# A change to a kernel

A Trainium2 kernel in Tile for eight cores. Each change is traced through the code before it is run; then its result is given, and at the end why.

## The inputs

From the reference program:

~~~python
kernel_name = 'mk_conv_preact_d2_conv_nchw512_33f758'
~~~

The reference program's inputs, by name, type and shape, before any split over the cores:

~~~text
x: bfloat16 [16, 512, 64, 64]
L0_conv_W: bfloat16 [512, 537]
L0_conv_bias: bfloat16 [512]
L1_conv_w1: bfloat16 [32, 512]
L1_conv_b1: bfloat16 [32]
L1_conv_w2: bfloat16 [512, 32]
L1_conv_b2: bfloat16 [512]
~~~

## The kernel

This version passes the check below.

~~~python
import numpy as np
import ml_dtypes
from concourse import mybir
from concourse.libnrt import get_dma_mask_from_physical, logical_to_physical_core_id
from concourse.libnrt import PhysicalAddress
from contextlib import ExitStack
import concourse.bass as bass
BF = mybir.dt.bfloat16
F32 = mybir.dt.float32
ET = mybir.EngineType
OP = mybir.AluOpType
AF = mybir.ActivationFunctionType
NEG = -3.0e38
Q = 1024
def input_shard_spec():
    return {"x": (("core_a", "core_b", "hbm"), None, None, None)}
def selectors():
    sel = np.zeros((128, 32 * 25 + 103), np.float32)
    for pr in range(2):
        for pc in range(16):
            for di in range(5):
                for dj in range(5):
                    sel[(pr + di) * 20 + pc + dj, (pr * 16 + pc) * 25 + di * 5 + dj] = 1.0
    return sel
def kernel(tc, ins, outs):
    nc = tc.nc
    x, out = ins["x"], outs[0]
    W, bias = ins["L0_conv_W"], ins["L0_conv_bias"]
    w1, b1, w2, b2 = ins["L1_conv_w1"], ins["L1_conv_b1"], ins["L1_conv_w2"], ins["L1_conv_b2"]
    xv = x.rearrange("b (c p) h w -> b c p (h w)", p=128)
    ov = out.rearrange("b (c p) h w -> b c p (h w)", p=128)
    oall = out.rearrange("(s b) (c p) h w -> b c p s (h w)", b=2, p=128)
    sel_h = nc.inline_tensor(selectors().astype(ml_dtypes.bfloat16))
    id_np = np.eye(128, dtype=np.float32)
    id_h = nc.inline_tensor(id_np.astype(ml_dtypes.bfloat16))
    grp_np = np.kron(np.eye(8, dtype=np.float32), np.full((16, 16), 1.0 / 16, np.float32))
    grp_h = nc.inline_tensor(grp_np)
    io_h = nc.inline_tensor(np.broadcast_to(np.arange(7, dtype=np.float32), (128, 4, 7)).copy())
    ones_np = np.zeros((128, 128), np.float32)
    ones_np[:25] = 1.0
    ones_h = nc.inline_tensor(ones_np.astype(ml_dtypes.bfloat16))
    with ExitStack() as es:
        cst = es.enter_context(tc.sbuf_pool(name="cst", bufs=1))
        big = es.enter_context(tc.sbuf_pool(name="big", bufs=1))
        xp = es.enter_context(tc.sbuf_pool(name="xp", bufs=7))
        wk = es.enter_context(tc.sbuf_pool(name="wk", bufs=2))
        sm = es.enter_context(tc.sbuf_pool(name="sm", bufs=2))
        dr = es.enter_context(tc.tile_pool(name="dr", bufs=8, space=bass.MemoryType.DRAM))
        psA = es.enter_context(tc.psum_pool(name="psA", bufs=4))
        psB = es.enter_context(tc.psum_pool(name="psB", bufs=4))
        fes = ExitStack()
        fx = fes.enter_context(tc.sbuf_pool(name="fx", bufs=1))
        fw = fes.enter_context(tc.sbuf_pool(name="fw", bufs=2))
        def ps(shape=(128, 512), dt=F32):
            return psA.tile(list(shape), dt, name="ps", tag="ps")
        def psb(shape=(128, 512)):
            return psB.tile(list(shape), F32, name="cb", tag="cb")
        xt = {}
        def load_x(b, cs=range(4)):
            for c in cs:
                t = xp.tile([128, 4096], BF, name="xt", tag="xt")
                eng = nc.sync if c % 2 == 0 or b else nc.scalar
                eng.dma_start(out=t[:], in_=xv[b, c])
                xt[b, c] = t
        nc.scalar.preload_act_table_set("natural_log_exp_and_others")
        load_x(0)
        ident = cst.tile([128, 128], BF, name="ident")
        nc.sync.dma_start(out=ident[:], in_=id_h[:])
        grp = cst.tile([128, 128], F32, name="grp")
        nc.sync.dma_start(out=grp[:], in_=grp_h[:])
        sel = fx.tile([128, 903], BF, name="sel")
        nc.sync.dma_start(out=sel[:], in_=sel_h[:])
        kio = cst.tile([128, 4, 7], F32, name="kio")
        nc.scalar.dma_start(out=kio[:], in_=io_h[:])
        small = cst.tile([128, 8], BF, name="small")
        nc.gpsimd.dma_start(out=small[:, 0:4], in_=bias.rearrange("(c p) -> p c", p=128))
        nc.gpsimd.dma_start(out=small[:, 4:8], in_=b2.rearrange("(c p) -> p c", p=128))
        b1r = cst.tile([32, 1], BF, name="b1r")
        nc.gpsimd.dma_start(out=b1r[:], in_=b1.rearrange("(e o) -> e o", o=1))
        bb = cst.tile([128, 8], F32, name="bb")
        nc.vector.tensor_copy(out=bb[:], in_=small[:])
        b1f = cst.tile([32, 1], F32, name="b1f")
        nc.vector.tensor_copy(out=b1f[:], in_=b1r[:])
        eps6 = cst.tile([128, 1], F32, name="eps6")
        nc.vector.memset(eps6[:], 1e-6)
        eps5 = cst.tile([128, 1], F32, name="eps5")
        nc.vector.memset(eps5[:], 1e-5)
        ones = cst.tile([128, 128], BF, name="ones")
        nc.sync.dma_start(out=ones[:], in_=ones_h[:])
        gt = fx.tile([128, 21760 + 16], BF, name="gt")
        nc.gpsimd.memset(gt[:, 21760:21776], 0.0)
        gf = gt[:, 0:21760]
        g = gf.rearrange("p (c C r w) -> p c C r w", c=4, C=4, r=68)
        nc.gpsimd.memset(g[:, :, :, 0:2, :], 0.0)
        nc.gpsimd.memset(g[:, :, :, 66:68, :], 0.0)
        nc.gpsimd.memset(g[:, :, 0, 2:66, 0:2], 0.0)
        nc.gpsimd.memset(g[:, :, 3, 2:66, 18:20], 0.0)
        P = []
        for k in range(1, 7):
            p_t = big.tile([128, 64, 66], BF, name=f"P{k}")
            nc.gpsimd.memset(p_t[:, :, 0:1], NEG)
            nc.gpsimd.memset(p_t[:, :, 65:66], NEG)
            P.append(p_t)
        HA = big.tile([128, 66, 64], BF, name="HA")
        nc.gpsimd.memset(HA[:, 0:1, :], NEG)
        nc.gpsimd.memset(HA[:, 65:66, :], NEG)
        HB = big.tile([128, 65, 64], BF, name="HB")
        nc.gpsimd.memset(HB[:, 0:1, :], NEG)
        nc.gpsimd.memset(HB[:, 64:65, :], NEG)
        wraw = HB[:].rearrange("p a b -> p (a b)")[:, 64:64 + 2148].rearrange("p (o c) -> p o c", o=4)
        nc.scalar.dma_start(out=wraw, in_=W.rearrange("(o p) c -> p o c", p=128))
        HAf = HA[:].rearrange("p a b -> p (a b)")
        w1r = HAf[0:32, 64:576]
        nc.gpsimd.dma_start(out=w1r, in_=w1[:, :])
        w2r = HAf[:, 1024:1152].rearrange("p (c e) -> p c e", c=4)
        nc.gpsimd.dma_start(out=w2r, in_=w2.rearrange("(c p) e -> p c e", p=128))
        gsn = fx.tile([128, 64, 64], BF, name="gsn")
        WT = fx.tile([128, 4, 512], BF, name="WT")
        W25 = fx.tile([128, 512], BF, name="W25")
        nc.vector.memset(W25[:], 0.0)
        w1T = cst.tile([128, 4, 32], F32, name="w1T")
        w2T = cst.tile([32, 512], F32, name="w2T")
        for k in range(4):
            pt = ps((128, 512), BF)
            for o in range(4):
                nc.tensor.transpose(pt[:, o * 128:(o + 1) * 128], wraw[:, o, k * 128:(k + 1) * 128], ident[:])
            nc.scalar.copy(out=WT[:, k, :], in_=pt[:])
        pt = ps((128, 512), BF)
        for o in range(4):
            nc.tensor.transpose(pt[0:25, o * 128:(o + 1) * 128], wraw[:, o, 512:537], ident[:])
        nc.scalar.copy(out=W25[0:25, :], in_=pt[0:25, :])
        pt = ps((128, 512), BF)
        for k in range(4):
            nc.tensor.transpose(pt[:, k * 32:(k + 1) * 32], w1r[:, k * 128:(k + 1) * 128], ident[0:32, 0:32])
        nc.scalar.copy(out=w1T[:], in_=pt[:, 0:128].rearrange("p (k e) -> p k e", k=4))
        pt = ps((128, 512), BF)
        for k in range(4):
            nc.tensor.transpose(pt[0:32, k * 128:(k + 1) * 128], w2r[:, k, :], ident[:])
        nc.scalar.copy(out=w2T[:], in_=pt[0:32, :])
        def group_stats(me, tag):
            pg = ps((128, 8))
            nc.tensor.matmul(pg[:], lhsT=grp[:], rhs=me[:].rearrange("p c t -> p (c t)"), start=True, stop=True)
            gm = sm.tile([128, 4, 2], F32, name="gm" + tag)
            nc.vector.tensor_copy(out=gm[:], in_=pg[:].rearrange("p (c t) -> p c t", t=2))
            r = sm.tile([128, 4], F32, name="r" + tag)
            nc.vector.tensor_tensor(out=r[:], in0=gm[:, :, 0], in1=gm[:, :, 0], op=OP.mult)
            nc.vector.tensor_tensor(out=r[:], in0=gm[:, :, 1], in1=r[:], op=OP.subtract)
            nc.scalar.activation(out=r[:], in_=r[:], func=AF.Ln, bias=eps5[:])
            nc.scalar.activation(out=r[:], in_=r[:], func=AF.Exp, scale=-0.5)
            return gm, r
        mes = {}
        def stats(b, cs=range(4)):
            if b not in mes:
                mes[b] = sm.tile([128, 4, 2], F32, name="me")
            me = mes[b]
            for c in cs:
                if b == 0 and c < 3:
                    st = sm.tile([128, 8, 6], F32, name="st")
                    for i in range(8):
                        nc.vector.bn_stats(out=st[:, i, :], in_=xt[b, c][:, i * 512:(i + 1) * 512])
                    nc.vector.bn_aggr(out=me[:, c, :], in_=st[:].rearrange("p a b -> p (a b)"))
                    sq1 = sm.tile([128, 1], F32, name="sq1")
                    nc.vector.tensor_tensor(out=sq1[:], in0=me[:, c, 0:1], in1=me[:, c, 0:1], op=OP.mult)
                    nc.vector.tensor_tensor(out=me[:, c, 1:2], in0=me[:, c, 1:2], in1=sq1[:], op=OP.add)
                else:
                    ac = sm.tile([128, 2, 4], F32, name="ac")
                    for i in range(4):
                        jk = fw.tile([128, 1024], BF, name="v")
                        nc.scalar.activation(out=jk[:], in_=xt[b, c][:, i * 1024:(i + 1) * 1024], func=AF.Copy, accum_out=ac[:, 0, i:i + 1])
                        jk = fw.tile([128, 1024], BF, name="v")
                        nc.scalar.activation(out=jk[:], in_=xt[b, c][:, i * 1024:(i + 1) * 1024], func=AF.Square, accum_out=ac[:, 1, i:i + 1])
                    nc.vector.tensor_reduce(out=me[:, c, :], in_=ac[:], op=OP.add, axis=mybir.AxisListType.X)
                    nc.vector.tensor_scalar(out=me[:, c, :], in0=me[:, c, :], scalar1=1.0 / 4096, scalar2=None, op0=OP.mult)
        def front(b):
            me = mes[b]
            gm, r = group_stats(me, "a")
            nb = sm.tile([128, 4], F32, name="nb")
            nc.vector.scalar_tensor_tensor(out=nb[:], in0=gm[:, :, 0], scalar=-1.0, in1=r[:], op0=OP.mult, op1=OP.mult)
            for c in range(4):
                x3 = xt[b, c][:].rearrange("p (h w) -> p h w", h=64)
                for C in range(4):
                    lo, hi = max(0, 16 * C - 2), min(64, 16 * C + 18)
                    o0 = lo - (16 * C - 2)
                    if b == 1 or c == 3:
                        nc.scalar.activation(out=g[:, c, C, 2:66, o0:o0 + hi - lo], in_=x3[:, :, lo:hi], func=AF.Identity,
                                             bias=nb[:, c:c + 1], scale=r[:, c:c + 1])
                        continue
                    nc.vector.tensor_scalar(out=g[:, c, C, 2:66, o0:o0 + hi - lo], in0=x3[:, :, lo:hi],
                                            scalar1=gm[:, c, 0:1], scalar2=r[:, c:c + 1], op0=OP.subtract, op1=OP.mult)
            gview = gsn[:].rearrange("p (R pr) (C pc) -> p pr pc R C", pr=2, pc=16)
            for h in range(2):
                T = fw.tile([128, 64, 32], BF, name="T")
                for j in range(4):
                    pt = psb() if b == 0 else ps()
                    for i in range(16):
                        R, C = h * 16 + j * 4 + i // 4, i % 4
                        for c in range(4):
                            nc.tensor.matmul(pt[:, i * 32:(i + 1) * 32], lhsT=gt[:, ((c * 4 + C) * 68 + 2 * R) * 20:((c * 4 + C) * 68 + 2 * R) * 20 + 128],
                                             rhs=g[:, c, C, 2 * R + 2:2 * R + 4, 2:18], start=(c == 0), stop=(c == 3))
                    nc.scalar.copy(out=T[:, j * 16:(j + 1) * 16, :], in_=pt[:].rearrange("p (a b) -> p a b", a=16))
                for j in range(4):
                    ph = psA.tile([128, 8, 64], F32, name="ph", tag="ps")
                    for i in range(8):
                        nc.tensor.matmul(ph[:, i, :], lhsT=sel[:, (j * 8 + i) * 25:(j * 8 + i) * 25 + 128], rhs=T[:, :, j * 8 + i], start=True, stop=True)
                    sq = fw.tile([128, 512], BF, name="sq", bufs=1)
                    nc.scalar.activation(out=sq[:], in_=ph[:].rearrange("p a b -> p (a b)"), func=AF.Square)
                    pn = ps()
                    nc.tensor.matmul(pn[:], lhsT=ones[:], rhs=sq[:], start=True, stop=True)
                    nrm = fw.tile([128, 512], F32, name="nrm")
                    nc.scalar.activation(out=pn[:], in_=pn[:], func=AF.Ln, bias=eps6[:])
                    nc.scalar.activation(out=nrm[:], in_=pn[:], func=AF.Exp, scale=-0.5)
                    nc.vector.tensor_tensor(out=gview[:, j // 2, 8 * (j % 2):8 * (j % 2) + 8, 16 * h:16 * h + 16, :],
                                            in0=ph[:].rearrange("p a (R C) -> p a R C", R=16),
                                            in1=nrm[:].rearrange("p (a R C) -> p a R C", a=8, R=16), op=OP.mult)
            me2 = sm.tile([128, 4, 2], F32, name="me2")
            for o in range(4):
                osl = slice(o * 128, (o + 1) * 128)
                a1 = sm.tile([128, 8], F32, name="a1")
                a2 = sm.tile([128, 4], F32, name="a2")
                y = xt[b, o]
                for t2 in range(4):
                    v = fw.tile([128, 1024], BF, name="v")
                    for tt in range(2):
                        t = t2 * 2 + tt
                        pm = ps()
                        for k in range(4):
                            nc.tensor.matmul(pm[:], lhsT=WT[:, k, osl], rhs=g[:, k, :, 2 + 8 * t:10 + 8 * t, 2:18].rearrange("p C r c -> p r C c"), start=(k == 0), stop=False)
                        nc.tensor.matmul(pm[:], lhsT=W25[:, osl], rhs=gsn[:, 8 * t:8 * t + 8, :], start=False, stop=True)
                        nc.scalar.activation(out=v[:, tt * 512:(tt + 1) * 512], in_=pm[:], func=AF.Relu, bias=bb[:, o:o + 1], accum_out=a1[:, t:t + 1])
                    ysl = y[:, t2 * 1024:(t2 + 1) * 1024]
                    nc.vector.tensor_tensor(out=ysl, in0=ysl, in1=v[:], op=OP.add)
                    nc.scalar.activation(out=v[:], in_=ysl, func=AF.Square, accum_out=a2[:, t2:t2 + 1])
                nc.vector.tensor_reduce(out=me2[:, o, 0:1], in_=a1[:], op=OP.add, axis=mybir.AxisListType.X)
                nc.vector.tensor_reduce(out=me2[:, o, 1:2], in_=a2[:], op=OP.add, axis=mybir.AxisListType.X)
            nc.vector.tensor_scalar(out=me2[:], in0=me2[:], scalar1=1.0 / 4096, scalar2=None, op0=OP.mult)
            nc.vector.tensor_tensor(out=me2[:, :, 0], in0=me2[:, :, 0], in1=me[:, :, 0], op=OP.add)
            gm2, r2 = group_stats(me2, "b")
            gap = sm.tile([128, 4], F32, name="gap")
            nc.vector.tensor_tensor(out=gap[:], in0=me2[:, :, 0], in1=gm2[:, :, 0], op=OP.subtract)
            nc.vector.tensor_tensor(out=gap[:], in0=gap[:], in1=r2[:], op=OP.mult)
            ph1 = ps((32, 1))
            for c in range(4):
                nc.tensor.matmul(ph1[:], lhsT=w1T[:, c, :], rhs=gap[:, c:c + 1], start=(c == 0), stop=(c == 3))
            hm = sm.tile([32, 1], F32, name="hm")
            nc.scalar.activation(out=hm[:], in_=ph1[:], func=AF.Relu, bias=b1f[:])
            ph2 = ps((128, 4))
            for c in range(4):
                nc.tensor.matmul(ph2[:, c:c + 1], lhsT=w2T[:, c * 128:(c + 1) * 128], rhs=hm[:], start=True, stop=True)
            s = sm.tile([128, 4], F32, name="s")
            nc.vector.tensor_tensor(out=s[:], in0=ph2[:], in1=bb[:, 4:8], op=OP.add)
            nc.vector.tensor_scalar(out=s[:], in0=s[:], scalar1=0.0, scalar2=None, op0=OP.max)
            qf = sm.tile([128, 4], F32, name="qf")
            ge = sm.tile([128, 4, 5], F32, name="ge")
            nc.vector.tensor_tensor(out=ge[:], in0=s[:].rearrange("p (c o) -> p c o", o=1).broadcast_to([128, 4, 5]), in1=kio[:, :, 1:6], op=OP.is_ge)
            nc.vector.tensor_reduce(out=qf[:], in_=ge[:], op=OP.add, axis=mybir.AxisListType.X)
            q1 = sm.tile([128, 4], F32, name="q1")
            nc.vector.tensor_scalar(out=q1[:], in0=qf[:], scalar1=1.0, scalar2=None, op0=OP.add)
            fb = sm.tile([128, 4], F32, name="fb")
            fs = sm.tile([128, 4], F32, name="fs")
            nc.vector.tensor_tensor(out=fb[:], in0=s[:], in1=qf[:], op=OP.subtract)
            nc.vector.tensor_tensor(out=fb[:], in0=fb[:], in1=r2[:], op=OP.mult)
            nc.vector.tensor_tensor(out=fs[:], in0=q1[:], in1=s[:], op=OP.subtract)
            nc.vector.tensor_tensor(out=fs[:], in0=fs[:], in1=r2[:], op=OP.mult)
            e1 = sm.tile([128, 4, 7], F32, name="e1")
            e2 = sm.tile([128, 4, 7], F32, name="e2")
            def bc(a):
                return a[:].rearrange("p (c o) -> p c o", o=1).broadcast_to([128, 4, 7])
            nc.vector.tensor_tensor(out=e1[:], in0=kio[:], in1=bc(qf), op=OP.is_equal)
            nc.vector.tensor_tensor(out=e1[:], in0=e1[:], in1=bc(fs), op=OP.mult)
            nc.vector.tensor_tensor(out=e2[:], in0=kio[:], in1=bc(q1), op=OP.is_equal)
            nc.vector.tensor_tensor(out=e2[:], in0=e2[:], in1=bc(fb), op=OP.mult)
            nc.vector.tensor_tensor(out=e1[:], in0=e1[:], in1=e2[:], op=OP.add)
            nc.vector.tensor_scalar(out=fb[:], in0=r2[:], scalar1=1.0, scalar2=None, op0=OP.add)
            nc.vector.tensor_tensor(out=e1[:, :, 0], in0=e1[:, :, 0], in1=fb[:], op=OP.add)
            cc_ = sm.tile([128, 4], F32, name="cc_")
            nc.vector.tensor_tensor(out=cc_[:], in0=gm2[:, :, 0], in1=r2[:], op=OP.mult)
            nc.vector.tensor_scalar(out=cc_[:], in0=cc_[:], scalar1=-2.0, scalar2=None, op0=OP.mult)
            return e1, cc_
        def pools(b, c, coef, cc_):
            y = xt[b, c]
            y3 = y[:].rearrange("p (h w) -> p h w", h=64)
            tt = nc.vector.tensor_tensor
            MX = OP.max
            M = HB[:, 1:64, :].rearrange("p a b -> p (a b)").rearrange("p (h w) -> p h w", h=64)
            tt(out=M, in0=y3[:, :, 0:63], in1=y3[:, :, 1:64], op=MX)
            tt(out=HA[:, 1:65, 1:63], in0=M[:, :, 0:62], in1=M[:, :, 1:63], op=MX)
            nc.vector.tensor_copy(out=HA[:, 1:65, 0:64:63], in_=M[:, :, 0:63:62])
            tt(out=HB[:, 1:64, :], in0=HA[:, 1:64, :], in1=HA[:, 2:65, :], op=MX)
            tt(out=P[0][:, :, 1:65], in0=HB[:, 0:64, :], in1=HB[:, 1:65, :], op=MX)
            for k in range(1, 6):
                tt(out=HA[:, 1:65, :], in0=P[k - 1][:, :, 0:64], in1=P[k - 1][:, :, 2:66], op=MX)
                tt(out=P[k][:, :, 1:65], in0=HA[:, 0:64, :], in1=HA[:, 2:66, :], op=MX)
            dg = wk.tile([128, 7, 128], BF, name="dg")
            for k in range(7):
                nc.scalar.activation(out=dg[:, k, :], in_=ident[:], func=AF.Copy, scale=coef[:, c, k:k + 1])
            for half in range(2):
                pm = [psb() for _ in range(4)]
                order = [0, 1, 2, 3, 4, 5, 6] if half == 0 else [6, 0, 1, 2, 3, 4, 5]
                for k in order:
                    for i in range(4):
                        t = half * 4 + i
                        rhs = y[:, t * 512:(t + 1) * 512] if k == 0 else P[k - 1][:, 8 * t:8 * t + 8, 1:65]
                        nc.tensor.matmul(pm[i][:], lhsT=dg[:, k, :], rhs=rhs, start=(k == order[0]), stop=(k == order[-1]))
                for i in range(4):
                    t = half * 4 + i
                    nc.scalar.activation(out=y[:, t * 512:(t + 1) * 512], in_=pm[i][:], func=AF.Identity, bias=cc_[:, c:c + 1])
        def send(b, c, lp, Q):
            y = xt[b, c]
            for q in range(4096 // Q):
                sl = slice(q * Q, (q + 1) * Q)
                if lp is dr:
                    lt = dr.tile([7, 128, Q], BF, name="dland")
                    slot = lambda i: lt[i]
                    src = lt[:, :, :].rearrange("s p q -> p s q")
                else:
                    lt = lp.tile([128, 7, Q], BF, name="land")
                    slot = lambda i: lt[:, i]
                    src = lt[:]
                with tc.collective(replica_groups=[list(range(8))], shared_outs=[lt[:]], sems=1, alternate_barrier_sems=True) as cc:
                    (recv,) = cc.sems
                    for arm in tc.SwitchCoreId([ET.Pool, ET.SP], n=128):
                        r = arm.logical % 8
                        root = arm.logical - r
                        rp = PhysicalAddress.from_phys(logical_to_physical_core_id(root))
                        if r == 0:
                            n = 0
                            for s in range(1, 8):
                                sp = logical_to_physical_core_id(root + s)
                                n += bin(get_dma_mask_from_physical(sp, arm.pa.phys)).count("1")
                            cc.wait_entry_barrier(synchronizes=[lt[:]])
                            cc.wait_inc(recv, n, acquire=[lt[:]])
                            nc.sync.dma_start(out=ov[b, c, :, sl], in_=y[:, sl])
                            nc.sync.dma_start(out=oall[b, c, :, 1:, sl], in_=src)
                        else:
                            cc.remote_dma(
                                slot(r - 1), y[:, sl], remote_sem=recv, pid=rp.pnc, routing_id=rp.rid,
                                dma_engine_mask=get_dma_mask_from_physical(arm.pa.phys, rp.phys),
                            )
        stats(0)
        coef0 = front(0)
        load_x(1, [0, 1, 2])
        stats(1, [0, 1, 2])
        pools(0, 0, *coef0)
        send(0, 0, dr, 2048)
        load_x(1, [3])
        stats(1, [3])
        coef1 = front(1)
        for c in range(1, 4):
            pools(0, c, *coef0)
            send(0, c, dr, 2048)
        fes.close()
        lp = es.enter_context(tc.sbuf_pool(name="lp", bufs=5))
        for c in range(4):
            pools(1, c, *coef1)
            send(1, c, lp, 1024)
~~~

## The check

Each version is built for the chip and then run in the instruction-level simulator with its race detector on. The run must end, and the outputs must be finite and agree with the reference within bounds. A version can fail by a data race, a semaphore race, a deadlock, NaN or inf, wrong values, a read of memory that it has not written, or a refusal by the build. The simulator fills memory that was never written with NaN and refuses most reads of bytes that still belong to an earlier tile. Tile gives a tile its slot at its first write; tiles of one tag take their slots in the order in which the code first writes them, while other ready work may be reordered; a deadlock over slots is found when the kernel is built.

## Change 1, to the kernel above

~~~diff
--- before.py
+++ after.py
@@ -36,13 +36,13 @@
     grp_np = np.kron(np.eye(8, dtype=np.float32), np.full((16, 16), 1.0 / 16, np.float32))
     grp_h = nc.inline_tensor(grp_np)
     io_h = nc.inline_tensor(np.broadcast_to(np.arange(7, dtype=np.float32), (128, 4, 7)).copy())
-    ones_np = np.zeros((128, 128), np.float32)
-    ones_np[:25] = 1.0
+    ones_np = np.zeros((128, 224), np.float32)
+    ones_np[:25, 96:128] = 1.0
     ones_h = nc.inline_tensor(ones_np.astype(ml_dtypes.bfloat16))
     with ExitStack() as es:
         cst = es.enter_context(tc.sbuf_pool(name="cst", bufs=1))
         big = es.enter_context(tc.sbuf_pool(name="big", bufs=1))
-        xp = es.enter_context(tc.sbuf_pool(name="xp", bufs=7))
+        xp = es.enter_context(tc.sbuf_pool(name="xp", bufs=8))
         wk = es.enter_context(tc.sbuf_pool(name="wk", bufs=2))
         sm = es.enter_context(tc.sbuf_pool(name="sm", bufs=2))
         dr = es.enter_context(tc.tile_pool(name="dr", bufs=8, space=bass.MemoryType.DRAM))
@@ -63,30 +63,15 @@
                 eng.dma_start(out=t[:], in_=xv[b, c])
                 xt[b, c] = t
         nc.scalar.preload_act_table_set("natural_log_exp_and_others")
+        ident = cst.tile([128, 128], BF, name="ident")
+        nc.scalar.dma_start(out=ident[:], in_=id_h[:])
         load_x(0)
-        ident = cst.tile([128, 128], BF, name="ident")
-        nc.sync.dma_start(out=ident[:], in_=id_h[:])
         grp = cst.tile([128, 128], F32, name="grp")
         nc.sync.dma_start(out=grp[:], in_=grp_h[:])
-        sel = fx.tile([128, 903], BF, name="sel")
-        nc.sync.dma_start(out=sel[:], in_=sel_h[:])
-        kio = cst.tile([128, 4, 7], F32, name="kio")
-        nc.scalar.dma_start(out=kio[:], in_=io_h[:])
-        small = cst.tile([128, 8], BF, name="small")
-        nc.gpsimd.dma_start(out=small[:, 0:4], in_=bias.rearrange("(c p) -> p c", p=128))
-        nc.gpsimd.dma_start(out=small[:, 4:8], in_=b2.rearrange("(c p) -> p c", p=128))
-        b1r = cst.tile([32, 1], BF, name="b1r")
-        nc.gpsimd.dma_start(out=b1r[:], in_=b1.rearrange("(e o) -> e o", o=1))
-        bb = cst.tile([128, 8], F32, name="bb")
-        nc.vector.tensor_copy(out=bb[:], in_=small[:])
-        b1f = cst.tile([32, 1], F32, name="b1f")
-        nc.vector.tensor_copy(out=b1f[:], in_=b1r[:])
         eps6 = cst.tile([128, 1], F32, name="eps6")
         nc.vector.memset(eps6[:], 1e-6)
         eps5 = cst.tile([128, 1], F32, name="eps5")
         nc.vector.memset(eps5[:], 1e-5)
-        ones = cst.tile([128, 128], BF, name="ones")
-        nc.sync.dma_start(out=ones[:], in_=ones_h[:])
         gt = fx.tile([128, 21760 + 16], BF, name="gt")
         nc.gpsimd.memset(gt[:, 21760:21776], 0.0)
         gf = gt[:, 0:21760]
@@ -107,36 +92,53 @@
         HB = big.tile([128, 65, 64], BF, name="HB")
         nc.gpsimd.memset(HB[:, 0:1, :], NEG)
         nc.gpsimd.memset(HB[:, 64:65, :], NEG)
-        wraw = HB[:].rearrange("p a b -> p (a b)")[:, 64:64 + 2148].rearrange("p (o c) -> p o c", o=4)
-        nc.scalar.dma_start(out=wraw, in_=W.rearrange("(o p) c -> p o c", p=128))
-        HAf = HA[:].rearrange("p a b -> p (a b)")
-        w1r = HAf[0:32, 64:576]
-        nc.gpsimd.dma_start(out=w1r, in_=w1[:, :])
-        w2r = HAf[:, 1024:1152].rearrange("p (c e) -> p c e", c=4)
-        nc.gpsimd.dma_start(out=w2r, in_=w2.rearrange("(c p) e -> p c e", p=128))
         gsn = fx.tile([128, 64, 64], BF, name="gsn")
+        nc.gpsimd.memset(gsn[:], 0.0)
+        sel = fx.tile([128, 903], BF, name="sel")
+        ones = cst.tile([128, 224], BF, name="ones")
+        kio = cst.tile([128, 4, 7], F32, name="kio")
+        small = cst.tile([128, 8], BF, name="small")
+        bb = cst.tile([128, 8], F32, name="bb")
+        b1f = cst.tile([32, 1], F32, name="b1f")
         WT = fx.tile([128, 4, 512], BF, name="WT")
         W25 = fx.tile([128, 512], BF, name="W25")
-        nc.vector.memset(W25[:], 0.0)
         w1T = cst.tile([128, 4, 32], F32, name="w1T")
         w2T = cst.tile([32, 512], F32, name="w2T")
-        for k in range(4):
+        def setup():
+            nc.sync.dma_start(out=sel[:], in_=sel_h[:])
+            wraw = HB[:].rearrange("p a b -> p (a b)")[:, 64:64 + 2148].rearrange("p (o c) -> p o c", o=4)
+            nc.sync.dma_start(out=wraw, in_=W.rearrange("(o p) c -> p o c", p=128))
+            nc.sync.dma_start(out=ones[:], in_=ones_h[:])
+            HAf = HA[:].rearrange("p a b -> p (a b)")
+            w1r = HAf[0:32, 64:576]
+            nc.sync.dma_start(out=w1r, in_=w1[:, :])
+            w2r = HAf[:, 1024:1152].rearrange("p (c e) -> p c e", c=4)
+            nc.sync.dma_start(out=w2r, in_=w2.rearrange("(c p) e -> p c e", p=128))
+            nc.sync.dma_start(out=kio[:], in_=io_h[:])
+            nc.gpsimd.dma_start(out=small[:, 0:4], in_=bias.rearrange("(c p) -> p c", p=128))
+            nc.gpsimd.dma_start(out=small[:, 4:8], in_=b2.rearrange("(c p) -> p c", p=128))
+            b1r = cst.tile([32, 1], BF, name="b1r")
+            nc.gpsimd.dma_start(out=b1r[:], in_=b1.rearrange("(e o) -> e o", o=1))
+            nc.gpsimd.tensor_copy(out=bb[:], in_=small[:])
+            nc.gpsimd.tensor_copy(out=b1f[:], in_=b1r[:])
+            nc.gpsimd.memset(W25[:], 0.0)
+            for k in range(4):
+                pt = ps((128, 512), BF)
+                for o in range(4):
+                    nc.tensor.transpose(pt[:, o * 128:(o + 1) * 128], wraw[:, o, k * 128:(k + 1) * 128], ident[:])
+                nc.vector.tensor_copy(out=WT[:, k, :], in_=pt[:])
             pt = ps((128, 512), BF)
             for o in range(4):
-                nc.tensor.transpose(pt[:, o * 128:(o + 1) * 128], wraw[:, o, k * 128:(k + 1) * 128], ident[:])
-            nc.scalar.copy(out=WT[:, k, :], in_=pt[:])
-        pt = ps((128, 512), BF)
-        for o in range(4):
-            nc.tensor.transpose(pt[0:25, o * 128:(o + 1) * 128], wraw[:, o, 512:537], ident[:])
-        nc.scalar.copy(out=W25[0:25, :], in_=pt[0:25, :])
-        pt = ps((128, 512), BF)
-        for k in range(4):
-            nc.tensor.transpose(pt[:, k * 32:(k + 1) * 32], w1r[:, k * 128:(k + 1) * 128], ident[0:32, 0:32])
-        nc.scalar.copy(out=w1T[:], in_=pt[:, 0:128].rearrange("p (k e) -> p k e", k=4))
-        pt = ps((128, 512), BF)
-        for k in range(4):
-            nc.tensor.transpose(pt[0:32, k * 128:(k + 1) * 128], w2r[:, k, :], ident[:])
-        nc.scalar.copy(out=w2T[:], in_=pt[0:32, :])
+                nc.tensor.transpose(pt[0:25, o * 128:(o + 1) * 128], wraw[:, o, 512:537], ident[:])
+            nc.vector.tensor_copy(out=W25[0:25, :], in_=pt[0:25, :])
+            pt = ps((128, 512), BF)
+            for k in range(4):
+                nc.tensor.transpose(pt[:, k * 32:(k + 1) * 32], w1r[:, k * 128:(k + 1) * 128], ident[0:32, 0:32])
+            nc.vector.tensor_copy(out=w1T[:], in_=pt[:, 0:128].rearrange("p (k e) -> p k e", k=4))
+            pt = ps((128, 512), BF)
+            for k in range(4):
+                nc.tensor.transpose(pt[0:32, k * 128:(k + 1) * 128], w2r[:, k, :], ident[:])
+            nc.vector.tensor_copy(out=w2T[:], in_=pt[0:32, :])
         def group_stats(me, tag):
             pg = ps((128, 8))
             nc.tensor.matmul(pg[:], lhsT=grp[:], rhs=me[:].rearrange("p c t -> p (c t)"), start=True, stop=True)
@@ -154,82 +156,105 @@
                 mes[b] = sm.tile([128, 4, 2], F32, name="me")
             me = mes[b]
             for c in cs:
-                if b == 0 and c < 3:
+                xc = xt[b, c]
+                if b == 0 and c < 2:
                     st = sm.tile([128, 8, 6], F32, name="st")
                     for i in range(8):
-                        nc.vector.bn_stats(out=st[:, i, :], in_=xt[b, c][:, i * 512:(i + 1) * 512])
+                        nc.vector.bn_stats(out=st[:, i, :], in_=xc[:, i * 512:(i + 1) * 512])
                     nc.vector.bn_aggr(out=me[:, c, :], in_=st[:].rearrange("p a b -> p (a b)"))
                     sq1 = sm.tile([128, 1], F32, name="sq1")
                     nc.vector.tensor_tensor(out=sq1[:], in0=me[:, c, 0:1], in1=me[:, c, 0:1], op=OP.mult)
                     nc.vector.tensor_tensor(out=me[:, c, 1:2], in0=me[:, c, 1:2], in1=sq1[:], op=OP.add)
+                    continue
+                ac = sm.tile([128, 2, 4], F32, name="ac")
+                nc.gpsimd.memset(ac[:], 0.0)
+                def pe_sum(src, dst):
+                    p1 = ps()
+                    for i in range(8):
+                        nc.tensor.matmul(p1[:], lhsT=ident[:], rhs=src(i), start=(i == 0), stop=(i == 7))
+                    jk = fw.tile([128, 512], BF, name="v")
+                    nc.scalar.activation(out=jk[:], in_=p1[:], func=AF.Copy, accum_out=dst)
+                pe_sum(lambda i: xc[:, i * 512:(i + 1) * 512], ac[:, 0, 0:1])
+                if b == 0 and c == 3:
+                    for hh in range(2):
+                        nc.vector.tensor_tensor(out=P[4][:, hh * 32:hh * 32 + 32, 1:65], in0=xc[:, hh * 2048:(hh + 1) * 2048].rearrange("p (h w) -> p h w", h=32),
+                                                in1=xc[:, hh * 2048:(hh + 1) * 2048].rearrange("p (h w) -> p h w", h=32), op=OP.mult)
+                    pe_sum(lambda i: P[4][:, 8 * i:8 * i + 8, 1:65], ac[:, 1, 0:1])
                 else:
-                    ac = sm.tile([128, 2, 4], F32, name="ac")
-                    for i in range(4):
-                        jk = fw.tile([128, 1024], BF, name="v")
-                        nc.scalar.activation(out=jk[:], in_=xt[b, c][:, i * 1024:(i + 1) * 1024], func=AF.Copy, accum_out=ac[:, 0, i:i + 1])
-                        jk = fw.tile([128, 1024], BF, name="v")
-                        nc.scalar.activation(out=jk[:], in_=xt[b, c][:, i * 1024:(i + 1) * 1024], func=AF.Square, accum_out=ac[:, 1, i:i + 1])
-                    nc.vector.tensor_reduce(out=me[:, c, :], in_=ac[:], op=OP.add, axis=mybir.AxisListType.X)
-                    nc.vector.tensor_scalar(out=me[:, c, :], in0=me[:, c, :], scalar1=1.0 / 4096, scalar2=None, op0=OP.mult)
+                    for hh in range(2):
+                        jk = fw.tile([128, 2048], BF, name="T", bufs=1)
+                        nc.scalar.activation(out=jk[:], in_=xc[:, hh * 2048:(hh + 1) * 2048], func=AF.Square, accum_out=ac[:, 1, hh:hh + 1])
+                nc.vector.tensor_reduce(out=me[:, c, :], in_=ac[:], op=OP.add, axis=mybir.AxisListType.X)
+                nc.vector.tensor_scalar(out=me[:, c, :], in0=me[:, c, :], scalar1=1.0 / 4096, scalar2=None, op0=OP.mult)
         def front(b):
             me = mes[b]
             gm, r = group_stats(me, "a")
             nb = sm.tile([128, 4], F32, name="nb")
             nc.vector.scalar_tensor_tensor(out=nb[:], in0=gm[:, :, 0], scalar=-1.0, in1=r[:], op0=OP.mult, op1=OP.mult)
-            for c in range(4):
-                x3 = xt[b, c][:].rearrange("p (h w) -> p h w", h=64)
-                for C in range(4):
-                    lo, hi = max(0, 16 * C - 2), min(64, 16 * C + 18)
-                    o0 = lo - (16 * C - 2)
+            for C in range(4):
+                lo, hi = max(0, 16 * C - 2), min(64, 16 * C + 18)
+                o0 = lo - (16 * C - 2)
+                for c in range(4):
+                    x3 = xt[b, c][:].rearrange("p (h w) -> p h w", h=64)
                     if b == 1 or c == 3:
                         nc.scalar.activation(out=g[:, c, C, 2:66, o0:o0 + hi - lo], in_=x3[:, :, lo:hi], func=AF.Identity,
                                              bias=nb[:, c:c + 1], scale=r[:, c:c + 1])
                         continue
                     nc.vector.tensor_scalar(out=g[:, c, C, 2:66, o0:o0 + hi - lo], in0=x3[:, :, lo:hi],
                                             scalar1=gm[:, c, 0:1], scalar2=r[:, c:c + 1], op0=OP.subtract, op1=OP.mult)
-            gview = gsn[:].rearrange("p (R pr) (C pc) -> p pr pc R C", pr=2, pc=16)
+            gview = gsn[:].rearrange("p (R pr) (C pc) -> p pr pc C R", pr=2, pc=16)
             for h in range(2):
-                T = fw.tile([128, 64, 32], BF, name="T")
+                T = fw.tile([128, 64, 32], BF, name="T", bufs=1)
                 for j in range(4):
                     pt = psb() if b == 0 else ps()
                     for i in range(16):
-                        R, C = h * 16 + j * 4 + i // 4, i % 4
+                        n = j * 16 + i
+                        C, R = 2 * h + n // 32, n % 32
                         for c in range(4):
-                            nc.tensor.matmul(pt[:, i * 32:(i + 1) * 32], lhsT=gt[:, ((c * 4 + C) * 68 + 2 * R) * 20:((c * 4 + C) * 68 + 2 * R) * 20 + 128],
+                            o0 = ((c * 4 + C) * 68 + 2 * R) * 20
+                            nc.tensor.matmul(pt[:, i * 32:(i + 1) * 32], lhsT=gt[:, o0:o0 + 128],
                                              rhs=g[:, c, C, 2 * R + 2:2 * R + 4, 2:18], start=(c == 0), stop=(c == 3))
-                    nc.scalar.copy(out=T[:, j * 16:(j + 1) * 16, :], in_=pt[:].rearrange("p (a b) -> p a b", a=16))
-                for j in range(4):
-                    ph = psA.tile([128, 8, 64], F32, name="ph", tag="ps")
-                    for i in range(8):
-                        nc.tensor.matmul(ph[:, i, :], lhsT=sel[:, (j * 8 + i) * 25:(j * 8 + i) * 25 + 128], rhs=T[:, :, j * 8 + i], start=True, stop=True)
-                    sq = fw.tile([128, 512], BF, name="sq", bufs=1)
-                    nc.scalar.activation(out=sq[:], in_=ph[:].rearrange("p a b -> p (a b)"), func=AF.Square)
-                    pn = ps()
-                    nc.tensor.matmul(pn[:], lhsT=ones[:], rhs=sq[:], start=True, stop=True)
-                    nrm = fw.tile([128, 512], F32, name="nrm")
+                    cp = nc.vector.tensor_copy if b == 0 else nc.scalar.copy
+                    cp(out=T[:, j * 16:(j + 1) * 16, :], in_=pt[:].rearrange("p (a b) -> p a b", a=16))
+                for jj in range(2):
+                    pn = psb() if b == 0 else ps()
+                    phs = []
+                    for i2 in range(2):
+                        j = jj * 2 + i2
+                        ph = psA.tile([128, 8, 64], F32, name="ph", tag="ps")
+                        phs.append(ph)
+                        for i in range(8):
+                            o0 = (j * 8 + i) * 25
+                            nc.tensor.matmul(ph[:, i, :], lhsT=sel[:, o0:o0 + 128], rhs=T[:, :, j * 8 + i], start=True, stop=True)
+                        sq = fw.tile([128, 512], BF, name="sq")
+                        nc.scalar.activation(out=sq[:], in_=ph[:].rearrange("p a b -> p (a b)"), func=AF.Square)
+                        nc.tensor.matmul(pn[:], lhsT=ones[:, 96 - 32 * i2:224 - 32 * i2], rhs=sq[:], start=(i2 == 0), stop=(i2 == 1))
+                    nrm = fw.tile([128, 512], F32, name="nrm", bufs=1)
                     nc.scalar.activation(out=pn[:], in_=pn[:], func=AF.Ln, bias=eps6[:])
                     nc.scalar.activation(out=nrm[:], in_=pn[:], func=AF.Exp, scale=-0.5)
-                    nc.vector.tensor_tensor(out=gview[:, j // 2, 8 * (j % 2):8 * (j % 2) + 8, 16 * h:16 * h + 16, :],
-                                            in0=ph[:].rearrange("p a (R C) -> p a R C", R=16),
-                                            in1=nrm[:].rearrange("p (a R C) -> p a R C", a=8, R=16), op=OP.mult)
+                    for i2 in range(2):
+                        j = jj * 2 + i2
+                        nc.vector.tensor_tensor(out=gview[0:32, j // 2, 8 * (j % 2):8 * (j % 2) + 8, 2 * h:2 * h + 2, :],
+                                                in0=phs[i2][0:32].rearrange("p a (C R) -> p a C R", C=2),
+                                                in1=nrm[32 * i2:32 * i2 + 32].rearrange("p (a C R) -> p a C R", a=8, C=2), op=OP.mult)
             me2 = sm.tile([128, 4, 2], F32, name="me2")
             for o in range(4):
                 osl = slice(o * 128, (o + 1) * 128)
                 a1 = sm.tile([128, 8], F32, name="a1")
-                a2 = sm.tile([128, 4], F32, name="a2")
+                a2 = sm.tile([128, 2], F32, name="a2")
                 y = xt[b, o]
-                for t2 in range(4):
-                    v = fw.tile([128, 1024], BF, name="v")
-                    for tt in range(2):
-                        t = t2 * 2 + tt
-                        pm = ps()
-                        for k in range(4):
-                            nc.tensor.matmul(pm[:], lhsT=WT[:, k, osl], rhs=g[:, k, :, 2 + 8 * t:10 + 8 * t, 2:18].rearrange("p C r c -> p r C c"), start=(k == 0), stop=False)
-                        nc.tensor.matmul(pm[:], lhsT=W25[:, osl], rhs=gsn[:, 8 * t:8 * t + 8, :], start=False, stop=True)
-                        nc.scalar.activation(out=v[:, tt * 512:(tt + 1) * 512], in_=pm[:], func=AF.Relu, bias=bb[:, o:o + 1], accum_out=a1[:, t:t + 1])
-                    ysl = y[:, t2 * 1024:(t2 + 1) * 1024]
+                for t in range(8):
+                    v = fw.tile([128, 512], BF, name="v")
+                    pm = ps()
+                    for k in range(4):
+                        nc.tensor.matmul(pm[:], lhsT=WT[:, k, osl], rhs=g[:, k, :, 2 + 8 * t:10 + 8 * t, 2:18].rearrange("p C r c -> p r C c"), start=(k == 0), stop=False)
+                    nc.tensor.matmul(pm[:], lhsT=W25[:, osl], rhs=gsn[:, 8 * t:8 * t + 8, :], start=False, stop=True)
+                    nc.scalar.activation(out=v[:], in_=pm[:], func=AF.Relu, bias=bb[:, o:o + 1], accum_out=a1[:, t:t + 1])
+                    ysl = y[:, t * 512:(t + 1) * 512]
                     nc.vector.tensor_tensor(out=ysl, in0=ysl, in1=v[:], op=OP.add)
-                    nc.scalar.activation(out=v[:], in_=ysl, func=AF.Square, accum_out=a2[:, t2:t2 + 1])
+                for hh in range(2):
+                    jk = fw.tile([128, 2048], BF, name="T", bufs=1)
+                    nc.scalar.activation(out=jk[:], in_=y[:, hh * 2048:(hh + 1) * 2048], func=AF.Square, accum_out=a2[:, hh:hh + 1])
                 nc.vector.tensor_reduce(out=me2[:, o, 0:1], in_=a1[:], op=OP.add, axis=mybir.AxisListType.X)
                 nc.vector.tensor_reduce(out=me2[:, o, 1:2], in_=a2[:], op=OP.add, axis=mybir.AxisListType.X)
             nc.vector.tensor_scalar(out=me2[:], in0=me2[:], scalar1=1.0 / 4096, scalar2=None, op0=OP.mult)
@@ -337,19 +362,18 @@
                                 dma_engine_mask=get_dma_mask_from_physical(arm.pa.phys, rp.phys),
                             )
         stats(0)
+        setup()
         coef0 = front(0)
-        load_x(1, [0, 1, 2])
-        stats(1, [0, 1, 2])
+        load_x(1)
         pools(0, 0, *coef0)
+        stats(1)
+        coef1 = front(1)
         send(0, 0, dr, 2048)
-        load_x(1, [3])
-        stats(1, [3])
-        coef1 = front(1)
         for c in range(1, 4):
             pools(0, c, *coef0)
             send(0, c, dr, 2048)
         fes.close()
-        lp = es.enter_context(tc.sbuf_pool(name="lp", bufs=5))
+        lp = es.enter_context(tc.sbuf_pool(name="lp", bufs=4))
         for c in range(4):
             pools(1, c, *coef1)
             send(1, c, lp, 1024)
~~~

### Trace

1. Hunks in order.
- `ones_np` becomes [128, 224] with ones at `[:25, 96:128]`. `xp` goes from 7 to 8 slots.
- `ident` is loaded first, on the scalar queue. The constant loads move into `setup()`, which runs after `stats(0)`. `gsn` gets a gpsimd memset.
- `setup()` copies PSUM out on vector instead of scalar. `bb`, `b1f` and `W25` are prepared on gpsimd.
- `stats`: `bn_stats` only for b=0, c<2. Otherwise PE sums through `ident`, with squares in `P[4]` or in tag `T`.
- `front`: loop order C then c, columns ordered (C, R), norms paired in one `pn`, tag `v` halved, `T` bufs=1, `sq` two slots, `nrm` one.
- Tail: `load_x(1)` whole, `front(1)` before `send(0, 0)`, `lp` from 5 to 4.

2. Space, since an 8 KiB slot is added. Bytes per partition, small tiles rounded up to 32.
- `cst`: 256+512+128+32+32+32+32+64+448+512+2048 = 4096.
- `big`: 6×8448 + 8448 + 8320 = 67456.
- `xp`: 8×8192 = 65536. `wk`: 2×1792 = 3584. `sm`: about 2304.
- `fx`: 1824+43552+8192+4096+1024 = 58688.
- `fw`: `v` 2×1024, `T` 4096, `sq` 2×1024, `nrm` 2048, in all 10240.

The sum is 211904. The Trainium skill's SBUF page gives 224 KiB less a 16 KiB descriptor carveout, which is 212992, so 1088 bytes remain. The rounding is an assumption, but a smaller one only helps. After `fes.close()`, 68928 bytes return and `lp` takes 4×14336 = 57344.

3. Are moved names written before they are read? `stats(0)` reads `ident`, `xt`, `P[4]`; `ident` is loaded ahead of `load_x(0)`. `group_stats` reads `grp` and `eps5`, both still ahead. `sel`, `ones`, `WT`, `W25`, `bb`, `w1T`, `w2T`, `kio` are all written in `setup()`, before `coef0 = front(0)`. In `setup()`, `wraw` covers HB elements 64 to 2211, between border row 0 (0..63) and row 64 (4096 on). `w1r` covers 64..575 of HA and `w2r` 1024..1151; neither touches HA's borders. `W25` is zeroed whole and then rows 0:25 are copied over it.

4. `pe_sum`: eight matmuls with `start=(i == 0)`, `stop=(i == 7)` add eight 512-column chunks through an identity in one fp32 bank. The Copy activation reduces those 512 columns into `ac[:, 0, 0:1]`. Is any of `ac` unwritten at `tensor_reduce`? It has 2×4 entries and Square fills only columns 0 and 1, or column 0 alone when c=3; `nc.gpsimd.memset(ac[:], 0.0)` fills the others. Division by 4096 gives the mean and the mean square, as `group_stats` expects.

5. `P[4]` as scratch: for b=0, c=3, halves hh=0,1 write rows 0..31 and 32..63, columns 1:65. `src(i)` reads rows 8i..8i+7, same columns, so i=7 ends at row 63. The NEG borders at columns 0 and 65 survive. `pools(0, 0)` rewrites the interior later, and Tile tracks that dependence. Rounding squares to bf16 averages out over a 16-channel group.

6. Column order in `front`. With h=0, j=0, i=0: n=0, C=0, R=0. With h=0, j=2, i=0: n=32, C=1, R=0. With h=1, j=3, i=15: n=63, C=3, R=31. `T[:, n, :]` therefore holds C-major positions, and each `ph[:, i, :]` has 64 columns (C 2, R 32). The output `gview[0:32, j // 2, 8 * (j % 2):..., 2 * h:2 * h + 2, :]` has shape 32, 8, 2, 32, matching `p a (C R) -> p a C R`. The index j*8+i equals pr*16+pc, so pr=j//2 and pc=8(j%2)+i. The largest lhsT start is (15·68+62)·20 = 21640, ending at 21768, under 21776; the tail is zeroed.

7. The paired norm. For i2=0 the slice is 96:224, so the ones land in output rows 0..31. For i2=1 it is 64:192, so they land in rows 32..63. The rest add zero. Could the second erase the first? It has `start=False`, and the intervening `ph` matmuls with `start=True` use another tile, hence another bank; the skill's PSUM page limits the clear to the bank written. Rows 64..127 hold zero, and Ln of 1e-6 is finite. `nrm[32 * i2:32 * i2 + 32]` therefore picks the right sums.

8. Legality of that multiply: in0 is PSUM at partition 0, in1 is SBUF at partition 0 or 32, out is SBUF at 0. Does the quadrant difference offend? The skill's VectorE page confines the hang and the NCC_IBIR297 refusal to SBUF inputs that start apart. Here only one input is in SBUF and only one in PSUM, and a differing output quadrant merely holds the instruction.

9. `gsn` rows 32..127 are no longer produced, yet `rhs=gsn[:, 8 * t:8 * t + 8, :]` reads all 128. `nc.gpsimd.memset(gsn[:], 0.0)` supplies them for both batches. Rows 25..31 hold finite products, against zero rows of `W25`.

10. Slots. For b=1 the tag `ps` sees first writes ph0, pn, ph1, then ph0' and pn'. With four slots pn' waits for a slot to come free; the first is pn's, whose last reader is the Exp, and that needs only earlier work. No cycle. For b=0, `pn` shares `cb` with `pt`, which is already drained by its vector copy. `T` with one slot: h=1's first copy waits for h=0's last `ph` matmul; no later write is needed for that. Later `jk` tiles under `T` follow in the same fashion. `nrm` behaves alike.

11. `v` is now [128, 512]: each of eight trips writes it whole, adds it to `ysl` and releases it. `a1` gets eight columns and `a2` two, both filled before their reductions. `bb` made on gpsimd is SBUF to SBUF, legal there; the PSUM copies went to vector.

12. The tail. Eight `xp` slots hold all eight tiles, so no load waits for a send. `pools(0, 0)` uses `cb` and `front(1)` uses only `ps`. `e1` and `cc_` have two slots for coef0 and coef1. `dr` is first written eight times. With four `lp` slots, a landing tile returns sooner, but `cc.wait_entry_barrier(synchronizes=[lt[:]])` stays on every use; what the helper emits is not printed. Sends keep the same order on all cores.

13. Weighing: no fault was found. The riskiest new access is the read of `gsn` rows 32..127, closed by the gpsimd memset. Remaining doubt is the 1088-byte margin and the multiply that mixes quadrants. The forecast is a pass.

Verdict before the run: it passes the check (chance of passing: 82 in 100).

### Result

The version passed the check.

## Why change 1 passed

A near version was refused by the build:

~~~text
ValueError: Not enough space for pool "fw" with 14 kb per partition, max_allocated=0 in MemoryType.SB. There was 10.90625 kb per partition left
Pool allocated at kernel.py:62
~~~

From that version to this one:

~~~diff
--- before.py
+++ after.py
@@ -182,6 +182,7 @@
                     pe_sum(lambda i: P[4][:, 8 * i:8 * i + 8, 1:65], ac[:, 1, 0:1])
                 else:
-                    jk = fw.tile([128, 4096], BF, name="T", bufs=1)
-                    nc.scalar.activation(out=jk[:], in_=xc[:], func=AF.Square, accum_out=ac[:, 1, 0:1])
+                    for hh in range(2):
+                        jk = fw.tile([128, 2048], BF, name="T", bufs=1)
+                        nc.scalar.activation(out=jk[:], in_=xc[:, hh * 2048:(hh + 1) * 2048], func=AF.Square, accum_out=ac[:, 1, hh:hh + 1])
                 nc.vector.tensor_reduce(out=me[:, c, :], in_=ac[:], op=OP.add, axis=mybir.AxisListType.X)
                 nc.vector.tensor_scalar(out=me[:, c, :], in0=me[:, c, :], scalar1=1.0 / 4096, scalar2=None, op0=OP.mult)
@@ -241,5 +242,5 @@
                 osl = slice(o * 128, (o + 1) * 128)
                 a1 = sm.tile([128, 8], F32, name="a1")
-                a2 = sm.tile([128, 1], F32, name="a2")
+                a2 = sm.tile([128, 2], F32, name="a2")
                 y = xt[b, o]
                 for t in range(8):
@@ -252,8 +253,9 @@
                     ysl = y[:, t * 512:(t + 1) * 512]
                     nc.vector.tensor_tensor(out=ysl, in0=ysl, in1=v[:], op=OP.add)
-                jk = fw.tile([128, 4096], BF, name="T", bufs=1)
-                nc.scalar.activation(out=jk[:], in_=y[:], func=AF.Square, accum_out=a2[:])
+                for hh in range(2):
+                    jk = fw.tile([128, 2048], BF, name="T", bufs=1)
+                    nc.scalar.activation(out=jk[:], in_=y[:, hh * 2048:(hh + 1) * 2048], func=AF.Square, accum_out=a2[:, hh:hh + 1])
                 nc.vector.tensor_reduce(out=me2[:, o, 0:1], in_=a1[:], op=OP.add, axis=mybir.AxisListType.X)
-                nc.vector.tensor_copy(out=me2[:, o, 1:2], in_=a2[:])
+                nc.vector.tensor_reduce(out=me2[:, o, 1:2], in_=a2[:], op=OP.add, axis=mybir.AxisListType.X)
             nc.vector.tensor_scalar(out=me2[:], in0=me2[:], scalar1=1.0 / 4096, scalar2=None, op0=OP.mult)
             nc.vector.tensor_tensor(out=me2[:, :, 0], in0=me2[:, :, 0], in1=me[:, :, 0], op=OP.add)
@@ -372,5 +374,5 @@
             send(0, c, dr, 2048)
         fes.close()
-        lp = es.enter_context(tc.sbuf_pool(name="lp", bufs=5))
+        lp = es.enter_context(tc.sbuf_pool(name="lp", bufs=4))
         for c in range(4):
             pools(1, c, *coef1)
~~~

The tightest place is SBUF. `xp` goes from `bufs=7` to `bufs=8`, which adds 8192 bytes per partition, so the pool `fw` must shrink to make room. In the passing version `fw` needs 2×1024 for `v`, 4096 for `T`, 2×1024 for `sq` and 2048 for `nrm`: 10240 bytes, or 10 KiB.

The near version declared `jk = fw.tile([128, 4096], BF, name="T", bufs=1)`. Slots of one tag take the largest tile, so `T` cost 8192 and `fw` came to 14336 bytes, the 14 kb of the message. The message gives 10.90625 kb left, which is 11168 bytes, so that version was 3168 bytes short.

The line that keeps it right is `jk = fw.tile([128, 2048], BF, name="T", bufs=1)`, run in two halves. It leaves 928 bytes, taking the space left as unchanged: `a2` grows by 4 bytes, within its padding. The halves stay correct because `accum_out=a2[:, hh:hh + 1]` and `ac[:, 1, hh:hh + 1]` fill separate columns that `tensor_reduce` adds.

`lp` with `bufs=4` needs 57344 bytes after `fes.close()`. Five slots would need 71680 against 68928 + 928 = 69856 (computed, not run). The limit is the message's; the tag rule is the Tile language's.

The trace in hindsight. Step 2 decided it, by adding the pools in bytes. Its "1088 bytes remain", repeated in step 13, is false. The pools other than `fw` add up to 201664, which would leave 11328 under the step's limit, but the message shows 11168, so 928 remain. Where the other 160 bytes go is not printed.

Step 4 says Square fills "column 0 alone when c=3". That holds only for b=0, where the Copy in `pe_sum` fills it; for b=1 and c=3 the Square loop fills both columns. The `memset` covers either case.

Step 8's last clause points at the wrong operand. Every vector output here starts at partition 0; by the held rule on the page that step cites, it is `in1` at partition 32, after a vector read of SBUF at partition 0, that holds the instruction. Its conclusion stands.

The result settles both doubts of step 13 in the build and simulator: the space margin and the multiply with mixed quadrants. On the chip they are not run. The helper's emitted barrier in step 12 rested on unprinted code.

To carry over. When a change adds a slot to a large pool and pays for it by shrinking scratch tiles, add every pool in bytes with each tag at its largest tile, and treat a remainder of about 1 KiB as open until the build confirms it.
